# A change to a kernel

A Trainium2 kernel in raw Bass. Each change is traced through the code before it is run; then its result is given, and at the end why.

## The inputs

The reference program's inputs, by name, type and shape:

~~~text
x: float32 [8, 512, 256]
ctx_1024: float32 [8, 1024, 256]
mask_BxSxS2_bk1: bool [8, 512, 1024]
L0_xattn_Wq: float32 [256, 256]
L0_xattn_bq: float32 [256]
L0_xattn_Wk: float32 [256, 256]
L0_xattn_bk: float32 [256]
L0_xattn_Wv: float32 [256, 256]
L0_xattn_bv: float32 [256]
L0_xattn_Wo: float32 [256, 256]
L0_xattn_bo: float32 [256]
L0_ffn_Ws1: float32 [256, 1024]
L0_ffn_bs1: float32 [1024]
L0_ffn_Ws2: float32 [512, 256]
L0_ffn_bs2: float32 [256]
L0_ffn_We1: float32 [12, 256, 1536]
L0_ffn_be1: float32 [12, 1536]
L0_ffn_We2: float32 [12, 768, 256]
L0_ffn_be2: float32 [12, 256]
L0_ffn_Wr: float32 [256, 12]
L0_ffn_br: float32 [12]
~~~

## The kernel

This version passes the check below. Parts that the changes do not touch are left out, as marked.

~~~python
# ... lines 1 to 6 stand in the diff
P = 128
B, TQ, TK, D = 8, 512, 1024, 256
H, DH = 16, 16
LEFT = 2
QT = TQ // P
DT = D // P
N = B * TQ
NT = N // P
KC = 256
NPAIR = H // 2
PARTS = 4
GROUPS = H // 4
E, HS, HR = 12, 512, 768
TAU = 1.5
# ... lines 21 to 27 stand in the diff
    LEFT_OVER = ("scattered", "rows_out", "ratio", "meta_link", "meta")
    ONLY_MASKED = ("mask_loaded", "mask_ready", "negm", "odd_last", "xn2_saved")
    def __init__(self, nc, ctx, name, chunks, buffers, masked, before=None):
        self.name, self.chunks, self.buffers, self.masked = name, chunks, buffers, masked
        c = len(chunks)
        self.nc_ = c
        self.per = dict(
# ... lines 35 to 37 left out
            qstk_w=32, qs_loaded=128, kstk_w=32 * c, kz_loaded=(96 if masked else 128) * c,
            s_mm=32 * c, max_done=32 * c, negm=1, mT_mm=1, mT_ready=1, m_saved=16, m_rows=32,
            st_mm=32 * c, exp_done=32 * c, pv_mm=8 * c, oT_ready=4, oX_mm=4, rec=4, on_ready=4,
            onT_mm=2, onT_set=2, o_mm=2, res_ready=1, x1_done=2, ln2_link=2, ve2=1, rstd2=1,
# ... lines 42 to 52 stand in the diff
                                                                B - LEFT if n in self.LEFT_OVER else B)
                          for n in self.per}
    def start_ahead(self, eng):
        for n, s in self.sem.items():
            if self.ahead[n]:
                eng.sem_inc(s, self.ahead[n])
    def until(self, eng, name, count, alone=False):
        if isinstance(count, int) and count <= 0:
            return
        eng.wait_ge(self.sem[name], count + self.ahead[name])
        if alone and not isinstance(count, int):
            eng.sem_inc(self.passed, 1)
    def of(self, name, b, k):
        return b * self.per[name] + k
BANKS = 3
# ... lines 68 to 74 stand in the diff
    def sb(name, shape, dt):
        return ctx.enter_context(nc.sbuf_tensor(f"{path.name}_{name}", shape, dt))
# ... lines 77 to 85 left out
    cbuf = sb("cbuf", [P, 2, D], FP32)
# ... lines 87 to 90 left out
    NV = C if general else 2
    Qs = [sb(f"Qs{u}", [P, NPAIR, TQ], FP16) for u in range(NB)]
    Kz = [sb(f"Kz{u}", [P, NPAIR, 2, KC], FP16) for u in range(nk)]
    V = [sb(f"V{u}", [P, 2, H, 32], FP32) for u in range(NV)]
    NPT = 4 if general else 8
    PT = sb("PT", [P, NPT, TQ], FP32)
    mx = sb("mx", [P, QT, H, C], FP32)
    negm = sb("negm", [P, 2, QT, H], FP32)
# ... lines 99 to 117 left out
    if not general:
        WORDS, LASTW = TK // 4, KC // 4
# ... lines 120 to 124 left out
        worst = sb("worst", [P, WORDS], I32)
        most = sb("most", [P, 1], FP32)
        odd_row = sb("odd_row", [P, 1], FP32)
    if general:
        xn2 = sb("xn2", [P, QT, DX], FP32)
        mask8 = sb("mask8", [P, QT, TK], U8)
        maskb = sb("maskb", [P, QT, TK], BF16)
    psS = [ctx.enter_context(nc.psum_tensor(f"{path.name}_psS{i}", [P, 512], FP32)) for i in range(2)]
    psT = [ctx.enter_context(nc.psum_tensor(f"{path.name}_psT{i}", [P, 512], FP32)) for i in range(2)]
    psV = ctx.enter_context(nc.psum_tensor(f"{path.name}_psV", [P, 512], FP32))
    psM = [ctx.enter_context(nc.psum_tensor(f"{path.name}_psM{i}", [P, 512], FP32)) for i in range(BANKS)]
    qstk, kstk = scratch["qstk"], scratch["kstk"]
    x_v = io["x"].rearrange("b (t p) d -> b p t d", p=P)
    c_v = io["ctx"].rearrange("b (c t p) d -> b c p t d", p=P, t=2)
# ... lines 139 to 146 left out
    def xn2_of(b):
        return xn2 if general else keep["xn2"][:, b * QT:(b + 1) * QT, :]
    def two(b):
        return 0 if general else b % 2
    def real(b):
# ... lines 152 to 157 stand in the diff
    def _(sp):
        def until_sp(name, count):
            until(sp, name, count, alone=True)
        def load_x(b):
            until_sp("xn_ready", of("xn_ready", b, 0))
            sp.dma_start(xbuf[:], x_v[b]).then_inc(sem["x_loaded"], 16)
        def load_ctx(b, i):
            until_sp("cT_mm", of("cT_mm", b, i))
            sp.dma_start(cbuf[:], c_v[b, path.chunks[i]]).then_inc(sem["ctx_loaded"], 16)
# ... lines 167 to 170 left out
        def write_q(b):
            until_sp("qs_loaded", of("qs_loaded", b, 0))
            for part, (tile, done) in enumerate(((qh, "qh"), (ql, "ql"))):
                until_sp(done, of(done, b, DT))
                sp.dma_start(qstk[part].rearrange("(o p) q -> p o q", p=P), tile[:]).then_inc(sem["qstk_w"], 16)
        def stack_q(b):
            until_sp("qstk_w", of("qstk_w", b, 32))
            until_sp("st_mm", of("st_mm", b - NB + 1, 0))
            for j in range(2):
                for s, part in enumerate((0, 1, 0)):
                    r = 64 * j + DH * s
                    src = qstk[part].rearrange("(t j r) q -> j r t q", j=2, r=DH)
                    sp.dma_start(qs(b)[r:r + DH, :, :], src[j]).then_inc(sem["qs_loaded"], 16)
                r = 64 * j + 48
                sp.dma_start(qs(b)[r:r + 1, :, :], scratch["zero_row"][:, 0:NPAIR, :]).then_inc(sem["qs_loaded"], 16)
        def write_k(b, i):
            n = sem_per["kz_loaded"] // C
            until_sp("kz_loaded", of("kz_loaded", b, n * i))
            for part, (tile, done) in enumerate(((kh, "kh"), (kl, "kl"))):
                until_sp(done, of(done, b, i + 1))
                sp.dma_start(kstk[part].rearrange("(o p) k -> p o k", p=P), tile[:]).then_inc(sem["kstk_w"], 16)
        def stack_k(b, i):
            until_sp("kstk_w", of("kstk_w", b, 32 * (i + 1)))
            until_sp("st_mm", of("st_mm", b - NB + 1, 0))
            for j in range(2):
                for s, part in enumerate((0, 0, 1)):
                    r = 64 * j + DH * s
                    src = kstk[part].rearrange("(t j r) k -> j r t k", j=2, r=DH)
                    sp.dma_start(kz(b, i)[r:r + DH, :, j, :], src[j]).then_inc(sem["kz_loaded"], 16)
                if not general:
                    r = 64 * j + 49
                    row = scratch["kmask"][b:b + 1, path.chunks[i] * KC:(path.chunks[i] + 1) * KC]
                    sp.dma_start(kz(b, i)[r:r + MASK_ROWS, :, j, :],
                                 row.unsqueeze(1).to_broadcast([MASK_ROWS, NPAIR, KC])).then_inc(sem["kz_loaded"], 16)
        def extra_rows():
            until_sp("cleared", 1)
            for j in range(2):
                r = 64 * j + 48
                for tile in Qs:
                    sp.dma_start(tile[r:r + DH, :, :], scratch["q_rows"].unsqueeze(1).to_broadcast([DH, NPAIR, TQ]))\
                        .then_inc(sem["extras"], 16)
                for tile in Kz:
                    sp.dma_start(tile[r:r + DH, :, j, :],
                                 scratch["k_rows"].unsqueeze(1).to_broadcast([DH, NPAIR, KC])).then_inc(sem["extras"], 16)
# ... lines 215 to 223 left out
        def save_xn2(b):
            until_sp("xn2_ready", of("xn2_ready", b, 1))
            sp.dma_start(keep["xn2"][:, bass.ds(b * QT, QT), 0:D], xn2[:, :, 0:D]).then_inc(sem["xn2_saved"], 16)
        def load_words(b):
            until_sp("odd_link", of("odd_link", b, 0))
            sp.dma_start(words[:].bitcast(U8), m_v[b]).then_inc(sem["words_loaded"], 16)
            sp.dma_start(shown[:].bitcast(U8), io["mask"][b, 0, TK - KC:TK].partition_broadcast(P))\
                .then_inc(sem["words_loaded"], 16)
        if general:
            extra_rows()
            until_sp("extras", sem_per["extras"])
# ... lines 235 to 250 left out
        def slot(b):
# ... lines 252 to 259 left out
            if real(b + 3):
                load_ctx(b + 3, 0)
            if real(b + 2):
                stack_q(b + 2)
            if b >= 0 and real(b + 1):
                load_words(b + 1)
# ... lines 266 to 279 stand in the diff
        down = dict(b=0, n=0, end=0)
        across = dict(b=0, n=0, end=0, share=0, turn=0)
# ... lines 282 to 303 left out
        def transposes(what, b, src, done, reader, these=range(DT)):
# ... lines 305 to 307 left out
                    mm = nc.tensor.transpose(ps[:, t * P:(t + 1) * P], src[:, t, dt * P:(dt + 1) * P], keep["ident"][:])
# ... lines 309 to 316 left out
        def x_T(b, dt):
            until(pe, "xn_ready", of("xn_ready", b, 1))
            transposes("xT", b, xn, "xT_mm", "xT_set", [dt])
        def c_T(b, i):
            until(pe, "ctx_loaded", of("ctx_loaded", b, 16 * (i + 1)))
            ps = misc("cT", b, "cT_set", i + 1)
            for dt in range(DT):
                for t in range(2):
                    mm = nc.tensor.transpose(ps[:, dt * KC + t * P:dt * KC + (t + 1) * P],
                                             cbuf[:, t, dt * P:(dt + 1) * P], keep["ident"][:])
            mm.then_inc(sem["cT_mm"], 1)
        def q_proj(b, o):
            until(pe, "xT_set", of("xT_set", b, 2))
            ps = misc(f"Q{o}", b, "ql", o + 1)
            nc.tensor.matmul(ps[:], keep["Wq"][:, 0, o * P:(o + 1) * P], xT[:, 0, :], start=True, stop=False)
            step()
            nc.tensor.matmul(ps[:], keep["Wq"][:, 1, o * P:(o + 1) * P], xT[:, 1, :], start=False, stop=True)\
                .then_inc(sem["q_mm"], 1)
        def k_proj(b, i):
            until(pe, "cT_set", of("cT_set", b, i + 1))
            ps = misc("K", b, "kl", i + 1)
            for o in range(DT):
                if o:
                    step()
                mm = product(ps[:, o * KC:(o + 1) * KC], w_cols("Wk", o * P, P), lambda dt: cT[:, dt, :])
            mm.then_inc(sem["k_mm"], 1)
        def v_proj(b, i):
            ps = misc("V", b, "v_ready", i + 1)
            for t in range(2):
                if t:
                    step()
                mm = product(ps[:, t * D:(t + 1) * D], lambda dt: cT[:, dt, t * P:(t + 1) * P], w_cols("Wv", 0, D))
            mm.then_inc(sem["v_mm"], 1)
        def scores(b, n):
# ... lines 351 to 355 left out
            if general:
                for j in range(2):
                    mm = nc.tensor.matmul(out[:, j * KC:(j + 1) * KC], keep["negI"][:],
                                          maskb[:, t, c * KC:(c + 1) * KC], start=False, stop=(j == 1))
            mm.then_inc(sem["s_mm"], 1)
# ... lines 361 to 369 stand in the diff
                until(pe, "max_done", of("max_done", b, 32))
            else:
                until(pe, "negm", of("negm", b, 1))
            ps = misc("mT", b, "mT_ready")
            for t in range(QT):
                mm = nc.tensor.transpose(ps[0:H, t * P:(t + 1) * P], negm[:, two(b), t, :], keep["ident"][:])
# ... lines 376 to 406 left out
                mm = nc.tensor.transpose(ps[:, t * P:(t + 1) * P], oT[:, g % 2, t * P:(t + 1) * P], keep["ident"][:])
# ... lines 408 to 467 left out
        def slot(b):
# ... lines 469 to 482 left out
                    one_score_T()
                    one_score()
# ... lines 485 to 490 stand in the diff
            step()
# ... lines 492 to 510 stand in the diff
                x2_T(b - 2)
            weigh(b - 1, 7)
# ... lines 513 to 522 left out
            step()
            if real(b - 1):
# ... lines 525 to 540 stand in the diff
            if real(b - 1):
                on_T(b - 1)
# ... lines 543 to 560 left out
            rest()
            if b == B:
# ... lines 563 to 569 stand in the diff
        def copy_T(what, dst, b, dt, done):
            nc.scalar.activation(dst[:, dt, :], psM[MISC[f"{what}{dt}"]][:], ACT.Copy).then_inc(sem[done], 1)
        def set_xT(b, dt):
            until(act, "q_mm", of("q_mm", b, 0))
            until(act, "xT_mm", of("xT_mm", b, dt + 1))
            copy_T("xT", xT, b, dt, "xT_set")
        def set_cT(b, i):
            until(act, "v_mm", of("v_mm", b, i))
            until(act, "cT_mm", of("cT_mm", b, i + 1))
            nc.scalar.activation(cT[:].rearrange("p a k -> p (a k)"), psM[MISC["cT"]][:], ACT.Copy).then_inc(sem["cT_set"], 1)
        def q_high(b, o):
            until(act, "qstk_w", of("qstk_w", b, 0))
            until(act, "q_mm", of("q_mm", b, o + 1))
            nc.scalar.activation(qh[:, o, :], psM[MISC[f"Q{o}"]][:], ACT.Identity, bias=keep["bqk"][:, o:o + 1])\
                .then_inc(sem["qh"], 1)
        def k_high(b, i):
            until(act, "kstk_w", of("kstk_w", b, 32 * i))
            until(act, "k_mm", of("k_mm", b, i + 1))
            for o in range(DT):
                ins = nc.scalar.activation(kh[:, o, :], psM[MISC["K"]][:, o * KC:(o + 1) * KC], ACT.Identity,
                                           bias=keep["bqk"][:, 2 + o:3 + o])
            ins.then_inc(sem["kh"], 1)
        def max_T(b):
            until(act, "m_rows", of("m_rows", b, 0))
            until(act, "mT_mm", of("mT_mm", b, 1))
            nc.scalar.activation(mT16[:], psM[MISC["mT"]][0:H, :], ACT.Copy).then_inc(sem["mT_ready"], 1)
        def exps(b, k, these=range(4)):
            for i in these:
# ... lines 598 to 601 left out
                nc.scalar.activation(PT[:, n % NPT, :], psT[n % 2][:], ACT.Exp).then_inc(sem["exp_done"], 1)
        def out_T(b, g):
            until(act, "oX_mm", of("oX_mm", b, g - 1))
            until(act, "pv_mm", of("pv_mm", b, 2 * C * (g + 1)))
            nc.scalar.activation(oT[:, g % 2, :], psV[:], ACT.Copy).then_inc(sem["oT_ready"], 1)
# ... lines 607 to 640 left out
        def slot(b):
# ... lines 642 to 644 left out
                        exps(batch, n // 4, [n % 4])
            exp(b - 1, 23, 24)
# ... lines 647 to 667 stand in the diff
                set_x2T(b - 2, 0)
            exp(b, 1)
# ... lines 670 to 672 left out
                out_T(b - 1, 3)
            exp(b, 2, 3, 4, 5, 6, 7, 8)
# ... lines 675 to 684 stand in the diff
            exp(b, 13)
            if real(b - 1):
                set_onT(b - 1, 1)
            exp(b, 14, 15, 16)
# ... lines 689 to 695 stand in the diff
        ahead = dict(b=None, n=0, left=0)
        def one_maximum():
            if ahead["left"]:
                maximum(ahead["b"], ahead["n"])
                ahead.update(n=ahead["n"] + 1, left=ahead["left"] - 1)
        def moments(b, src, st, mom, link):
            for t in range(QT):
                ins = nc.vector.bn_stats(st[:, t, :], src[:, t, :])
            ins.then_inc(sem[link], 1)
            until(dve, link, of(link, b, 1), alone=True)
            for t in range(QT):
                ins = nc.vector.bn_aggr(mom[:, t, :], st[:, t, :])
            ins.then_inc(sem[link], 1)
        def normalise(src, mom, rs, dst):
            for t in range(QT):
                ins = nc.vector.tensor_scalar(dst[:, t, 0:D], src[:, t, :], mom[:, t, 0:1], rs[:, t:t + 1],
                                              ALU.subtract, ALU.mult)
            return ins
        def ln1_moments(b):
            until(dve, "x_loaded", of("x_loaded", b, 16), alone=True)
            moments(b, xbuf, stats, mv, "ln1_link")
        def ln1(b):
            until(dve, "rstd1", of("rstd1", b, 1))
            until(dve, "xT_mm", of("xT_mm", b, 0))
            normalise(xbuf, mv, rstd, xn).then_inc(sem["xn_ready"], 1)
        def q_low(b, o):
            until(dve, "qstk_w", of("qstk_w", b, 0))
            until(dve, "qh", of("qh", b, o + 1))
            nc.vector.scalar_tensor_tensor(ql[:, o, :], psM[MISC[f"Q{o}"]][:], keep["bqk"][:, o:o + 1], qh[:, o, :],
                                           ALU.add, ALU.subtract).then_inc(sem["ql"], 1)
        def k_low(b, i):
            until(dve, "kstk_w", of("kstk_w", b, 32 * i))
            until(dve, "kh", of("kh", b, i + 1))
            for o in range(DT):
                ins = nc.vector.scalar_tensor_tensor(kl[:, o, :], psM[MISC["K"]][:, o * KC:(o + 1) * KC],
                                                     keep["bqk"][:, 2 + o:3 + o], kh[:, o, :], ALU.add, ALU.subtract)
            ins.then_inc(sem["kl"], 1)
        def v_bias(b, i):
            until(dve, "pv_mm", of("pv_mm", b - (0 if general else NV - 1), 0))
            until(dve, "v_mm", of("v_mm", b, i + 1))
            for t in range(2):
                ins = nc.vector.tensor_tensor(vs(b, i)[:, t, :, 0:DH],
                                              psM[MISC["V"]][:, t * D:(t + 1) * D].rearrange("p (h r) -> p h r", h=H),
                                              keep["bv"][:].rearrange("p (h r) -> p h r", h=H), ALU.add)
            ins.then_inc(sem["v_ready"], 1)
# ... lines 741 to 755 left out
                                        AX.X, ALU.max, negate=True).then_inc(sem["negm"], 1)
# ... lines 757 to 787 left out
                                    keep["br"][:].unsqueeze(1).to_broadcast([P, QT, E]), ALU.add).then_inc(sem["rt_link"], 1)
        def route(b, beside=None):
# ... lines 790 to 809 left out
            ins.then_inc(sem["rt_link"], 1)
# ... lines 811 to 814 left out
        def places(b):
# ... lines 816 to 823 left out
            for k in range(2):
                ins = nc.vector.tensor_tensor(picked[:, k, :, :], place[:], keep["pick"][:, k, bass.ds(b * QT, QT), :], ALU.mult)
            ins.then_inc(sem["place_link"], 1)
# ... lines 827 to 837 left out
        def odd_keys(b):
# ... lines 839 to 844 left out
            nc.vector.tensor_tensor(diff[:, WORDS - LASTW:], sums[:, WORDS - LASTW:], shown4[:], ALU.bitwise_xor)\
                .then_inc(sem["odd_link"], 1)
# ... lines 847 to 854 stand in the diff
                until(dve, "st_mm", of("st_mm", b, 0))
                nc.vector.tensor_copy(maskb[:], mask8[:]).then_inc(sem["mask_ready"], 1)
                ln1_moments(b)
                ln1(b)
# ... lines 859 to 877 left out
        def slot(b):
            def begin(k):
                if real(b + 1):
                    ahead.update(b=b + 1, n=sum(SCORES[:k]), left=SCORES[k])
# ... lines 882 to 889 stand in the diff
            begin(0)
# ... lines 891 to 901 left out
            if real(b - 2):
# ... lines 903 to 915 stand in the diff
            if real(b - 1):
# ... lines 917 to 927 left out
            if real(b - 2):
# ... lines 929 to 939 stand in the diff
            if real(b):
# ... lines 941 to 949 left out
            if b == B - 1:
# ... lines 951 to 959 stand in the diff
        def rstd_of(b, mom, link, rs, done, half):
            until(pool, link, of(link, b, 2))
# ... lines 962 to 964 left out
            nc.gpsimd.tensor_tensor(rs[:], rs[:], keep["minus_half"][:], ALU.pow).then_inc(sem[done], 1)
        def res_bias(b):
            until(pool, "res_loaded", of("res_loaded", b, 16))
            for t in range(QT):
                ins = nc.gpsimd.tensor_tensor(xres[:, t, :], xres[:, t, :], keep["bo"][:], ALU.add)
            ins.then_inc(sem["res_ready"], 1)
        def keep_x1(b):
            until(pool, "x1_done", of("x1_done", b, 2))
            for t in range(QT):
                ins = nc.gpsimd.tensor_tensor(keep["acc"][:, bass.ds(b * QT + t, 1), :].rearrange("p o d -> p (o d)"),
                                              xres[:, t, :], keep["bs2"][:], ALU.add)
            ins.then_inc(sem["acc_done"], 1)
        def scatter(b):
            until(pool, "place_link", of("place_link", b, 5), alone=True)
            for t in range(QT):
                for k in range(2):
                    pool.indirect_dma_start(out=scratch["xs"][:, :],
                                            out_offset=bass.IndirectOffsetOnAxis(ap=pos[two(b)][:, k, t:t + 1], axis=0),
                                            in_=xn2_of(b)[:, t, :], in_offset=None, bounds_check=X_ROWS - 1)\
                        .then_inc(sem["scattered"], 16)
        def meta(b):
            rows = xn2_of(b)
# ... lines 987 to 989 left out
            nc.gpsimd.tensor_copy(rows[:, :, D + 3], keep["tok"][:, now])
            nc.gpsimd.tensor_scalar(mix[0][:], ratios[:], 1.0, None, ALU.add).then_inc(sem["meta_link"], 1)
            until(pool, "meta_link", of("meta_link", b, 1), alone=True)
            nc.gpsimd.tensor_tensor(mix[1][:], mix[0][:], keep["minus_one"][:, 0:QT], ALU.pow).then_inc(sem["meta_link"], 1)
            until(pool, "meta_link", of("meta_link", b, 2))
            nc.gpsimd.tensor_tensor(mix[2][:], ratios[:], mix[1][:], ALU.mult).then_inc(sem["meta"], 1)
            until(pool, "meta", of("meta", b, 1), alone=True)
            nc.gpsimd.tensor_copy(rows[:, :, D + 1], mix[2][:])
            nc.gpsimd.tensor_tensor(rows[:, :, D + 2], mix[1][:], mix[2][:], ALU.subtract).then_inc(sem["meta"], 1)
# ... lines 999 to 1008 left out
        def rstd1(b):
# ... lines 1010 to 1028 stand in the diff
                rstd2_(b)
                keep_x1(b)
# ... lines 1031 to 1034 left out
        def slot(b):
# ... lines 1036 to 1045 left out
            if real(b - 4) and not left_over(b - 4):
                rows_out(b - 4)
# ... lines 1048 to 1150 stand in the diff
    keep = {}
    for w, n in (("Wq", D), ("Wk", D), ("Wv", D), ("Wo", D), ("Wr", E)):
        keep[w] = sb(w, [P, DT, n], FP32)
    keep["bqk"] = sb("bqk", [P, 4], FP32)
    for v, n in (("bv", D), ("bo", D), ("bs2", D), ("br", E)):
        keep[v] = sb(v, [P, n], FP32)
    keep["ident"] = sb("ident", [P, P], FP32)
    keep["negI"] = sb("negI", [P, P], BF16)
    keep["ones16"] = sb("ones16", [P, P], FP16)
    keep["ones32"] = sb("ones32", [P, 1], FP32)
    keep["below"] = sb("below", [P, P], FP16)
    keep["region"] = sb("region", [P, E], FP32)
    keep["next_row"] = sb("next_row", [P, E], FP32)
    keep["row"] = sb("row", [P, 2, NT], FP32)
    keep["iota_i"] = sb("iota_i", [P, E], I32)
    keep["iota_e"] = sb("iota_e", [P, E], FP32)
    keep["minus_half"] = sb("minus_half", [P, QT], FP32)
    keep["acc"] = sb("acc", [P, NT, D], FP32)
    keep["xn2"] = sb("xn2", [P, NT, DX], FP32)
    keep["topf"] = sb("topf", [P, NT, 2], FP32)
    keep["tok"] = sb("tok", [P, NT], I32)
    keep["minus_one"] = sb("minus_one", [P, LEFT * QT], FP32)
# ... lines 1173 to 1176 left out
def scratch_tensors(nc):
    def dram(name, shape, dt):
        return nc.dram_tensor(name, shape, dt).ap()
    return dict(qstk=dram("qstk", [2, D, TQ], FP16), kstk=dram("kstk", [2, D, KC], FP16),
                xs=dram("expert_in", [X_ROWS, DX], FP32),
                max_rows=dram("max_rows", [H, TQ], FP16), kmask=dram("kmask_rows", [B, TK], FP16), q_rows=dram("q_rows", [DH, TQ], FP16),
                k_rows=dram("k_rows", [DH, KC], FP16), zero_row=dram("zero_row", [1, NPAIR, TQ], FP16))
NB = 256
NBT = NB // P
NBLK = (2 * N + E * (NB - 1)) // NB
REGION = N + NB
X_ROWS = E * REGION + NB
# ... lines 1189 to 1199 left out
        self.per = dict(x_loaded=16, xT_mm=1, xh=1, xl=1, h_mm=pairs, gelu=pairs, act=pairs, acth=pairs,
                        actl=pairs, y_mm=1, y_ready=1, meta_loaded=16, w_link=1, w_set=1, t_link=2, t_set=1, y_scaled=1, added=16 * NBT, row_done=1)
        self.ahead = dict(self.per, added=0)
        self.passed = ctx.enter_context(nc.semaphore(f"{name}_passed"))
        self.sem = {n: ctx.enter_context(nc.semaphore(f"{name}_{n}")) for n in self.per}
    start_ahead, until, of = Path.start_ahead, Path.until, Path.of
# ... lines 1206 to 1209 left out
def feed_forward(nc, io, keep, scratch, shared, expert):
    ctx = ExitStack()
    def sb(name, shape, dt):
        return ctx.enter_context(nc.sbuf_tensor(f"ff_{name}", shape, dt))
    def semaphore(name):
        return ctx.enter_context(nc.semaphore(f"ff_{name}"))
# ... lines 1216 to 1282 left out
    link, cleared, zeroed = semaphore("link"), semaphore("cleared"), semaphore("zeroed")
    scattered, last_ready = semaphore("scattered"), semaphore("last_ready")
# ... lines 1285 to 1291 left out
    stored = semaphore("stored")
# ... lines 1293 to 1295 left out
    def of(stage, name, m, k=0):
# ... lines 1297 to 1299 left out
    def experts(eng, before, body, piece=None):
# ... lines 1301 to 1339 left out
    block = ctx.enter_context(nc.Block())
# ... lines 1341 to 1344 left out
        def until(stage, name, count):
            stage.until(sp, name, count, alone=True)
        def load_shared(m):
            until(shared, "xT_mm", of(shared, "xT_mm", m))
            sp.dma_start(xrow[shared][:], keep["xn2"][:, bass.ds(m * NBT, NBT), 0:D]).then_inc(shared.sem["x_loaded"], 16)
# ... lines 1350 to 1405 left out
        nc.gpsimd.tensor_copy(last[:, :, D + 3], keep["tok"][:, now])
        nc.gpsimd.tensor_scalar(mix[0][:], ratio[:], 1.0, None, ALU.add).then_inc(meta_link, 1)
        pool.wait_ge(meta_link, 1)
        nc.gpsimd.tensor_tensor(mix[1][:], mix[0][:], keep["minus_one"][:], ALU.pow).then_inc(meta_link, 1)
# ... lines 1410 to 1459 left out
            mm = nc.tensor.transpose(psB[:, 72 * i:72 * i + n], b_raw[0:n, i, :], keep["ident"][0:n, 0:n])
# ... lines 1461 to 1501 left out
                mm = nc.tensor.matmul(psB[:, 256 + t * E:256 + (t + 1) * E], keep["below" if s == t else "ones16"][:],
                                      chosen[:, s, :], start=(s == 0), stop=(s == t))
# ... lines 1504 to 1508 left out
                mm = nc.tensor.matmul(psB[:, 320 + e * NBT + j:321 + e * NBT + j], passed_by[:, q, e, :], keep["ones16"][:, 0:1],
                                      start=(t == 0), stop=(q == len(LISTS) - 1 or LISTS[q + 1][0] > j))
# ... lines 1511 to 1522 left out
        for hi, lo, src in shared_parts:
# ... lines 1524 to 1534 left out
        def ffn(stage, m, gate_bias, more, beside=None):
# ... lines 1536 to 1587 left out
    def _(dve):
# ... lines 1589 to 1594 left out
        for i, (hi, lo, src) in enumerate(shared_parts):
# ... lines 1596 to 1616 left out
            nc.vector.tensor_copy(tokf[:], keep["tok"][:, 0:SEEN])
# ... lines 1618 to 1644 left out
        def ffn(stage, m, bias, more, result, beside=None):
# ... lines 1646 to 1693 left out
        def row_weights(n, j):
# ... lines 1695 to 1698 left out
            if j == 4:
                expert.until(dve, "w_link", of(expert, "w_link", n, 1), alone=True)
                expert.until(dve, "y_scaled", of(expert, "y_scaled", n), alone=True)
                nc.vector.tensor_tensor(wrow[:], eq[:], rowmeta[:, :, 1], ALU.add).then_inc(expert.sem["w_set"], 1)
# ... lines 1703 to 1708 left out
        def expert_rows(e):
            def rows(n):
                expert.until(dve, "y_scaled", of(expert, "y_scaled", n))
                for i in range(NBT):
                    ins = nc.vector.tensor_tensor(ysb[:, i, :], psY[i][:, 0:D], b2[:, bass.ds(e, 1), :].rearrange("p o d -> p (o d)"), ALU.add)
# ... lines 1714 to 1716 left out
            nc.vector.tensor_copy(e_now[:], keep["iota_e"][:, bass.ds(e, 1)])
# ... lines 1718 to 1723 left out
def xattn_moe(nc, io):
    ctx = ExitStack()
    with ctx:
        keep, scratch = keep_tensors(nc, ctx), scratch_tensors(nc)
# ... lines 1728 to 1735 stand in the diff
        feed_forward(nc, io, keep, scratch, shared, expert)
_INS = dict(x="x", ctx="ctx_1024", mask="mask_BxSxS2_bk1", Wq="L0_xattn_Wq", bq="L0_xattn_bq", Wk="L0_xattn_Wk",
            bk="L0_xattn_bk", Wv="L0_xattn_Wv", bv="L0_xattn_bv", Wo="L0_xattn_Wo", bo="L0_xattn_bo",
            Ws1="L0_ffn_Ws1", bs1="L0_ffn_bs1", Ws2="L0_ffn_Ws2", bs2="L0_ffn_bs2", We1="L0_ffn_We1",
            be1="L0_ffn_be1", We2="L0_ffn_We2", be2="L0_ffn_be2", Wr="L0_ffn_Wr", br="L0_ffn_br")
def kernel(**inputs):
# ... lines 1742 to 1746 left out
    arrays, io = {}, {}
    for short, name in _INS.items():
        a = _np.ascontiguousarray(inputs[name])
        arrays[f"in_{name}_dram"] = a
        io[short] = nc.dram_tensor(f"in_{name}_dram", a.shape, _mybir.dt.from_np(a.dtype), kind="ExternalInput").ap()
    io["out"] = nc.dram_tensor("out_0_dram", (B, TQ, D), FP32, kind="ExternalOutput").ap()
# ... lines 1753 to 1755 left out
~~~

## The check

Each version is built for the chip and then run in the instruction-level simulator with its race detector on. The run must end, and the outputs must be finite and agree with the reference within bounds. A version can fail by a data race, a semaphore race, a deadlock, NaN or inf, wrong values, a read of memory that it has not written, or a refusal by the build. The simulator fills memory that was never written with NaN and refuses most reads of bytes that still belong to an earlier tile.

## Change 1, to the kernel above

~~~diff
--- before.py
+++ after.py
@@ -1,6 +1,7 @@
 import concourse.bass as bass
 from concourse import mybir
 from contextlib import ExitStack
+import struct
 FP32, FP16, BF16 = mybir.dt.float32, mybir.dt.float16, mybir.dt.bfloat16
 I32, U32, U8 = mybir.dt.int32, mybir.dt.uint32, mybir.dt.uint8
 ALU, ACT, AX = mybir.AluOpType, mybir.ActivationFunctionType, mybir.AxisListType
@@ -21,7 +22,8 @@
 DX = D + 8
 EPS = 1e-5
 MASKED = -60000.0
-MASK_ROWS = 14
+MASK_ROWS = 15
+ONES_PAIR = struct.unpack('f', struct.pack('I', 0x3C003C00))[0]
 NEG = -1e30
 class Path:
     ONCE = ("cleared", "extras", "began")
@@ -42,11 +44,11 @@
             xn2_ready=1, xn2_saved=16, acc_done=1, x2T_mm=2, x2_set=2, r_mm=1, rt_link=5,
             picks_ready=1, rank_mm=1, place_link=5, scattered=16 * 2 * QT, rows_out=1, ratio=1, meta_link=2, meta=2,
             words_loaded=32, summed=QT - 1, odd_link=2,
-            odd_last=1, worst=1, began=1, cleared=1, extras=16 * 2 * (buffers + max(buffers, c)))
+            odd_last=1, worst=1, began=1 if masked else buffers + 1, cleared=1 if masked else buffers, extras=16 * 2 * (buffers + max(buffers, c)) if masked else 0)
         if before is None:
             self.passed = ctx.enter_context(nc.semaphore(f"{name}_passed"))
             self.sem = {n: ctx.enter_context(nc.semaphore(f"{name}_{n}")) for n in self.per}
-            self.ahead = dict(self.per, scattered=0)
+            self.ahead = {n: self.per[n] if n in self.ONLY_MASKED and n != "odd_last" else 0 for n in self.per}
         else:
             self.passed, self.sem = before.passed, before.sem
             self.ahead = {n: before.ahead[n] + before.per[n] * (0 if n in self.ONLY_MASKED else 1 if n in self.ONCE else
@@ -68,7 +70,7 @@
 MISC = dict(oX1=2, mT=0, xT0=0, xT1=1, Q0=0, Q1=2, x2T0=1, x2T1=1, oX2=1, R=0, oX3=2, V=1, cT=0, K=0, onT0=2, onT1=2, O0=1,
             rank=2, O1=0, oX0=1, odd=2)
 SCORES = (0, 4, 5, 5, 4, 5, 5, 4)
-def attention(nc, path, io, keep, scratch):
+def attention(nc, path, io, keep, scratch, stages=()):
     ctx = ExitStack()
     C, NB, general = path.nc_, path.buffers, path.masked
     sem, until, of, sem_per = path.sem, path.until, path.of, path.per
@@ -152,6 +154,18 @@
         return 0 <= b < B
     def left_over(b):
         return not general and b >= B - LEFT
+    if not general:
+        names = ["Wq", "Wk", "Wv", "Wo"]
+        raw = {w: PT[:, i, :].rearrange("p (o d) -> p o d", o=DT) for i, w in enumerate(names)}
+        kmask = PT[0:B, 4, :].bitcast(FP16)
+        mask_row = PT[0:B, 5, 0:TK // 4].bitcast(U8)
+        raw_b = PT[0:4, 6, 0:P]
+        rows = PT[0:DH, 7, :].bitcast(FP16)
+        region_i = negm[:].rearrange("p u t h -> p (u t h)").bitcast(I32)[:, 0:E]
+        raw_loaded = {w: ctx.enter_context(nc.semaphore(f"{w}_loaded")) for w in names}
+        names_of = ("bv_loaded", "row_loaded", "bias_loaded", "small", "consts", "rows_set", "kmask_set", "link", "stored",
+                    "ident_set", "w_mm", "w_set", "bias_mm", "bias_set")
+        (bv_loaded, row_loaded, bias_loaded, small, consts, rows_set, kmask_set, link, stored, ident_set, w_mm, w_set, bias_mm, bias_set) = (ctx.enter_context(nc.semaphore(f"first_{n}")) for n in names_of)
     nc.disable_value_cache = general
     block = ctx.enter_context(nc.Block())
     @block.sync
@@ -266,14 +280,45 @@
             if real(b + 2):
                 write_k(b + 2, 0)
                 stack_k(b + 2, 0)
+        def load_raw(w):
+            sp.dma_start(raw[w], io[w].rearrange("(o p) d -> p o d", p=P)).then_inc(raw_loaded[w], 16)
         load_x(0)
-        load_ctx(0, 0)
+        load_raw("Wq")
+        for i, v in enumerate(("bq", "bk")):
+            sp.dma_start(raw_b[2 * i:2 * i + 2, :], io[v].rearrange("(o p) -> o p", p=P)).then_inc(bias_loaded, 16)
+        load_raw("Wv")
+        sp.dma_start(keep["bv"][:], io["bv"].partition_broadcast(P)).then_inc(bv_loaded, 16)
+        sp.wait_ge(rows_set, 1)
+        sp.dma_start(scratch["zero_row"], rows[1:2, 512:1024].unsqueeze(1).to_broadcast([1, NPAIR, TQ])).then_inc(stored, 16)
+        sp.dma_start(scratch["q_rows"], rows[:, 0:512]).then_inc(stored, 16)
+        sp.dma_start(scratch["k_rows"], rows[:, 512:512 + KC]).then_inc(stored, 16)
+        sp.wait_ge(kmask_set, 1)
+        sp.dma_start(scratch["kmask"], kmask).then_inc(stored, 16)
+        load_x(1)
+        load_ctx(1, 0)
+        write_k(0, 0)
+        write_q(0)
+        sp.wait_ge(stored, 64)
+        until_sp("cleared", 1)
+        stack_k(0, 0)
+        stack_q(0)
+        load_raw("Wo")
+        sp.dma_start(keep["Wr"][:], io["Wr"].rearrange("(t p) e -> p t e", p=P)).then_inc(small, 16)
+        for v in ("bo", "bs2", "br"):
+            sp.dma_start(keep[v][:], io[v].partition_broadcast(P)).then_inc(small, 16)
+        load_x(2)
+        load_ctx(2, 0)
         load_words(0)
-        load_x(1)
-        extra_rows()
-        until_sp("extras", sem_per["extras"])
-        for b in range(-2, B + 1):
+        write_k(1, 0)
+        write_q(1)
+        until_sp("cleared", NB)
+        stack_k(1, 0)
+        stack_q(1)
+        load_x(3)
+        for b in range(B + 1):
             slot(b)
+        for stage in stages:
+            stage.start_ahead(sp)
     @block.tensor
     def _(pe):
         held = [None] * BANKS
@@ -361,9 +406,8 @@
         def stacks_ready(b):
             until(pe, "qs_loaded", of("qs_loaded", b + 1, 0))
             until(pe, "kz_loaded", of("kz_loaded", b + 1, 0))
-            if general or b == 0:
+            if general:
                 until(pe, "extras", sem_per["extras"])
-            if general:
                 until(pe, "mask_ready", of("mask_ready", b, 1))
         def m_T(b):
             if C == 1:
@@ -485,6 +529,7 @@
             def weigh(batch, k):
                 if real(batch):
                     weighted(batch, k)
+            ahead = b >= 0 and real(b + 2)
             begin(0)
             if real(b - 1):
                 o_X(b - 1, 1)
@@ -492,19 +537,19 @@
             if real(b):
                 m_T(b)
             step()
-            if real(b + 2):
+            if ahead:
                 x_T(b + 2, 0)
             weigh(b - 1, 5)
             step()
             rest()
             begin(1)
-            if real(b + 2):
+            if ahead:
                 x_T(b + 2, 1)
                 q_proj(b + 2, 0)
             weigh(b - 1, 6)
             rest()
             begin(2)
-            if real(b + 2):
+            if ahead:
                 q_proj(b + 2, 1)
             step()
             if real(b - 2):
@@ -525,16 +570,16 @@
                 o_X(b - 1, 3)
             rest()
             begin(4)
-            if real(b + 1):
+            if b >= 0 and real(b + 1):
                 v_proj(b + 1, 0)
             step()
             weigh(b, 1)
             step()
-            if real(b + 2):
+            if ahead:
                 c_T(b + 2, 0)
             rest()
             begin(5)
-            if real(b + 2):
+            if ahead:
                 k_proj(b + 2, 0)
             step()
             weigh(b, 2)
@@ -563,7 +608,40 @@
                 until(pe, "odd_last", 2)
                 nc.tensor.matmul(misc("odd", B - 1, "odd_last", 5 - B)[0:1, 0:1], odd_row[:], keep["ones32"][:], start=True,
                                  stop=True).then_inc(sem["odd_last"], 1)
-        for b in range(-2, B + 2):
+        def weight_T(i, out):
+            pe.wait_ge(raw_loaded[names[i]], 16)
+            if i > 1:
+                pe.wait_ge(w_set, i - 1)
+            for dt in range(DT):
+                for o in range(DT):
+                    mm = nc.tensor.transpose(out[:, dt * D + o * P:dt * D + (o + 1) * P],
+                                             raw[names[i]][:, o, dt * P:(dt + 1) * P], keep["ident"][:])
+            mm.then_inc(w_mm, 1)
+        pe.wait_ge(ident_set, 1)
+        pe.wait_ge(bias_loaded, 32)
+        nc.tensor.transpose(psV[:, 0:4], raw_b, keep["ident"][0:4, 0:4]).then_inc(bias_mm, 1)
+        weight_T(0, psT[0])
+        weight_T(1, psT[1])
+        c_T(0, 0)
+        pe.wait_ge(w_set, 2)
+        k_proj(0, 0)
+        x_T(0, 0)
+        x_T(0, 1)
+        q_proj(0, 0)
+        q_proj(0, 1)
+        weight_T(2, psT[0])
+        pe.wait_ge(w_set, 3)
+        v_proj(0, 0)
+        c_T(1, 0)
+        k_proj(1, 0)
+        x_T(1, 0)
+        x_T(1, 1)
+        q_proj(1, 0)
+        q_proj(1, 1)
+        weight_T(3, psT[1])
+        pe.wait_ge(small, 16 * 4)
+        pe.wait_ge(w_set, 4)
+        for b in range(-1, B + 2):
             slot(b)
     @block.scalar
     def _(act):
@@ -647,21 +725,22 @@
             if real(b):
                 max_T(b)
             exp(b - 1, 25)
-            if real(b + 2):
+            ahead = b >= 0 and real(b + 2)
+            if ahead:
                 set_xT(b + 2, 0)
             if real(b - 1):
                 out_T(b - 1, 2)
             exp(b - 1, 26, 27)
-            if real(b + 2):
+            if ahead:
                 set_xT(b + 2, 1)
             exp(b - 1, 28)
             if real(b - 3) and not left_over(b - 3):
                 ratio(b - 3)
             exp(b - 1, 29)
-            if real(b + 2):
+            if ahead:
                 q_high(b + 2, 0)
             exp(b - 1, 30, 31)
-            if real(b + 2):
+            if ahead:
                 q_high(b + 2, 1)
             exp(b, 0)
             if real(b - 2):
@@ -675,10 +754,10 @@
             if real(b):
                 out_T(b, 0)
             exp(b, 9)
-            if real(b + 2):
+            if ahead:
                 set_cT(b + 2, 0)
             exp(b, 10, 11, 12)
-            if real(b + 2):
+            if ahead:
                 k_high(b + 2, 0)
             if real(b - 1):
                 set_onT(b - 1, 0)
@@ -689,7 +768,34 @@
             if real(b):
                 out_T(b, 1)
             exp(b, 17, 18, 19, 20, 21, 22)
-        for b in range(-2, B + 2):
+        def set_weight(i, src):
+            act.wait_ge(w_mm, i + 1)
+            nc.scalar.activation(keep[names[i]][:].rearrange("p a d -> p (a d)"), src[:], ACT.Copy,
+                                 scale=DH ** -0.5 if names[i] == "Wq" else 1.0).then_inc(w_set, 1)
+        act.dma_start(cbuf[:], c_v[0, path.chunks[0]]).then_inc(sem["ctx_loaded"], 16)
+        act.dma_start(raw["Wk"], io["Wk"].rearrange("(o p) d -> p o d", p=P)).then_inc(raw_loaded["Wk"], 16)
+        act.dma_start(mask_row, io["mask"][:, 0, :]).then_inc(row_loaded, 16)
+        act.wait_ge(bias_mm, 1)
+        nc.scalar.activation(keep["bqk"][:, 0:2], psV[:, 0:2], ACT.Copy, scale=DH ** -0.5)
+        nc.scalar.activation(keep["bqk"][:, 2:4], psV[:, 2:4], ACT.Copy).then_inc(bias_set, 1)
+        act.wait_ge(bias_set, 1)
+        set_weight(0, psT[0])
+        set_weight(1, psT[1])
+        set_cT(0, 0)
+        k_high(0, 0)
+        set_xT(0, 0)
+        set_xT(0, 1)
+        q_high(0, 0)
+        q_high(0, 1)
+        set_weight(2, psT[0])
+        set_cT(1, 0)
+        k_high(1, 0)
+        set_xT(1, 0)
+        set_xT(1, 1)
+        q_high(1, 0)
+        q_high(1, 1)
+        set_weight(3, psT[1])
+        for b in range(-1, B + 2):
             slot(b)
     @block.vector
     def _(dve):
@@ -847,8 +953,39 @@
             until(dve, "odd_link", of("odd_link", b, 2))
             nc.vector.tensor_tensor(worst[:], worst[:], diff[:], ALU.bitwise_or).then_inc(sem["worst"], 1)
             until(dve, "worst", of("worst", b, 1))
+        def clear(u):
+            nc.vector.memset(Qs[u][:].rearrange("p t q -> p (t q)").bitcast(FP32), ONES_PAIR)
+            both = Kz[u][:].rearrange("p t j k -> p t (j k)").bitcast(FP32)
+            nc.vector.memset(both, 0.0).then_inc(sem["began"], 1)
+            until(dve, "began", u + 1)
+            nc.vector.memset(both[32:64, :, 0:KC // 2], ONES_PAIR)
+            nc.vector.memset(both[96:128, :, KC // 2:KC], ONES_PAIR).then_inc(sem["cleared"], 1)
+        if not general:
+            clear(0)
+            dve.wait_ge(row_loaded, 16)
+            nc.vector.tensor_scalar(kmask, mask_row, MASKED, None, ALU.mult).then_inc(kmask_set, 1)
+            for tile in V:
+                nc.vector.memset(tile[:, :, :, DH + 1:32], 0.0)
+                nc.vector.memset(tile[:, :, :, DH:DH + 1], 1.0)
+            ln1_moments(0)
+            ln1(0)
+            dve.wait_ge(bias_set, 1)
+            k_low(0, 0)
+            q_low(0, 0)
+            q_low(0, 1)
+            dve.wait_ge(bv_loaded, 16)
+            v_bias(0, 0)
+            ln1_moments(1)
+            clear(1)
+            ln1(1)
+            k_low(1, 0)
+            q_low(1, 0)
+            q_low(1, 1)
+            clear(2)
+            dve.wait_ge(small, 16 * 4)
+            dve.wait_ge(consts, 1)
         nc.vector.tensor_copy(keep["next_row"][:], keep["region"][:]).then_inc(sem["began"], 1)
-        until(dve, "began", 1)
+        until(dve, "began", sem_per["began"])
         if general:
             with dve.Fori(0, B) as b:
                 until(dve, "mask_loaded", of("mask_loaded", b, 16))
@@ -882,8 +1019,6 @@
             def rest():
                 while ahead["left"]:
                     one_maximum()
-            if b == -1:
-                until(dve, "cleared", 1)
             if b == B + 1:
                 until(dve, "odd_last", 3)
                 nc.vector.tensor_copy(keep["odd_i"][:], psM[MISC["odd"]][0:1, 0:1]).then_inc(sem["odd_last"], 1)
@@ -903,13 +1038,14 @@
                 ln2(b - 2)
             rest()
             begin(2)
-            if real(b + 2):
+            ahead_two = b >= 0 and real(b + 2)
+            if ahead_two:
                 q_low(b + 2, 0)
             one_maximum()
             one_maximum()
             if real(b + 3):
                 ln1_moments(b + 3)
-            if real(b + 2):
+            if ahead_two:
                 q_low(b + 2, 1)
             rest()
             begin(3)
@@ -929,11 +1065,11 @@
                 route(b - 2, one_maximum)
             rest()
             begin(5)
-            if real(b + 1):
+            if b >= 0 and real(b + 1):
                 v_bias(b + 1, 0)
             rest()
             begin(6)
-            if real(b + 2):
+            if ahead_two:
                 k_low(b + 2, 0)
             one_maximum()
             one_maximum()
@@ -951,9 +1087,7 @@
                 nc.vector.tensor_reduce(most[:], worst[:], AX.X, ALU.max).then_inc(sem["odd_last"], 1)
                 until(dve, "odd_last", 1)
                 nc.vector.tensor_scalar(odd_row[:], most[:], 0.0, None, ALU.not_equal).then_inc(sem["odd_last"], 1)
-        ln1_moments(0)
-        ln1(0)
-        for b in range(-2, B + 2):
+        for b in range(-1, B + 2):
             slot(b)
     @block.gpsimd
     def _(pool):
@@ -1010,19 +1144,38 @@
             rstd_of(b, mv, "ln1_link", rstd, "rstd1", "ve1")
         def rstd2_(b):
             rstd_of(b, mv2, "ln2_link", rstd2, "rstd2", "ve2")
+        def constants():
+            nc.gpsimd.memset(keep["minus_half"][:], -0.5)
+            nc.gpsimd.memset(keep["ident"][:], 0.0).then_inc(link, 1)
+            pool.wait_ge(link, 1)
+            nc.gpsimd.affine_select(out=keep["ident"][:], in_=keep["ident"][:], compare_op=ALU.not_equal, fill=1.0,
+                                    base=0, pattern=[[-1, P]], channel_multiplier=1).then_inc(ident_set, 1)
+            nc.gpsimd.memset(rows[:, 512:1024], 0.0)
+            nc.gpsimd.memset(rows[:, 0:512], 1.0).then_inc(link, 1)
+            pool.wait_ge(link, 2)
+            nc.gpsimd.memset(rows[0:1, 0:512], 0.0)
+            nc.gpsimd.memset(rows[0:1, 512:512 + KC], 1.0).then_inc(rows_set, 1)
+            nc.gpsimd.memset(keep["minus_one"][:], -1.0)
+            nc.gpsimd.iota(keep["tok"][:], pattern=[[P, NT]], base=0, channel_multiplier=1)
+            nc.gpsimd.iota(region_i, pattern=[[REGION, E]], base=0, channel_multiplier=0)
+            nc.gpsimd.memset(keep["ones32"][:], 1.0)
+            nc.gpsimd.memset(keep["ones16"][:], 1.0)
+            nc.gpsimd.iota(keep["iota_i"][:], pattern=[[1, E]], base=0, channel_multiplier=0).then_inc(link, 1)
+            pool.wait_ge(link, 3)
+            pool.wait_ge(ident_set, 1)
+            nc.gpsimd.affine_select(out=keep["below"][:], in_=keep["ones16"][:], compare_op=ALU.is_gt, fill=0.0,
+                                    base=0, pattern=[[1, P]], channel_multiplier=-1)
+            nc.gpsimd.tensor_copy(keep["iota_e"][:], keep["iota_i"][:])
+            nc.gpsimd.tensor_copy(keep["region"][:], region_i)
+            nc.gpsimd.tensor_scalar(keep["negI"][:], keep["ident"][:], NEG, None, ALU.mult).then_inc(consts, 1)
         if general:
             nc.gpsimd.memset(xn2[:, :, D + 4:DX], 0.0)
-        else:
-            rstd1(0)
-            nc.gpsimd.memset(worst[:], 0)
-            nc.gpsimd.memset(keep["xn2"][:, :, D + 4:DX], 0.0)
-        for tile in Kz:
-            nc.gpsimd.memset(tile[:], 0.0)
-        for tile in V:
-            nc.gpsimd.memset(tile[:, :, :, DH + 1:32], 0.0)
-            ins = nc.gpsimd.memset(tile[:, :, :, DH:DH + 1], 1.0)
-        ins.then_inc(sem["cleared"], 1)
-        if general:
+            for tile in Kz:
+                nc.gpsimd.memset(tile[:], 0.0)
+            for tile in V:
+                nc.gpsimd.memset(tile[:, :, :, DH + 1:32], 0.0)
+                ins = nc.gpsimd.memset(tile[:, :, :, DH:DH + 1], 1.0)
+            ins.then_inc(sem["cleared"], 1)
             with pool.Fori(0, B) as b:
                 rstd1(b)
                 res_bias(b)
@@ -1048,103 +1201,17 @@
             if real(b - 3) and not left_over(b - 3):
                 meta(b - 3)
                 scatter(b - 3)
-        for b in range(-2, B + 2):
+        constants()
+        rstd1(0)
+        nc.gpsimd.memset(worst[:], 0)
+        nc.gpsimd.memset(keep["xn2"][:, :, D + 4:DX], 0.0)
+        rstd1(1)
+        pool.wait_ge(small, 16 * 4)
+        for b in range(-1, B + 2):
             slot(b)
         rows_out(B - LEFT - 1)
     nc.disable_value_cache = False
     ctx.close()
-def setup(nc, ctx, io, keep, scratch, path_list):
-    inner = ExitStack()
-    def sb(name, shape, dt):
-        return inner.enter_context(nc.sbuf_tensor(f"setup_{name}", shape, dt))
-    def sem(name):
-        return ctx.enter_context(nc.semaphore(f"setup_{name}"))
-    names = ["Wq", "Wk", "Wv", "Wo"]
-    raw = [sb(f"raw{w}", [P, DT, D], FP32) for w in names]
-    raw_b = sb("raw_b", [4, P], FP32)
-    mask_row = sb("mask_row", [B, TK], U8)
-    kmask = sb("kmask", [B, TK], FP16)
-    rows = sb("rows", [DH, 1024], FP16)
-    region_i = sb("region_i", [P, E], I32)
-    psA = [inner.enter_context(nc.psum_tensor(f"setup_ps{i}", [P, 512], FP32)) for i in range(2)]
-    loaded, consts, w_mm, w_set = sem("loaded"), sem("consts"), sem("w_mm"), sem("w_set")
-    link, stored, dve_link = sem("link"), sem("stored"), sem("dve_link")
-    small = sem("small")
-    block = inner.enter_context(nc.Block())
-    @block.sync
-    def _(sp):
-        for i, w in enumerate(names):
-            sp.dma_start(raw[i][:], io[w].rearrange("(o p) d -> p o d", p=P)).then_inc(loaded, 16)
-        sp.dma_start(keep["Wr"][:], io["Wr"].rearrange("(t p) e -> p t e", p=P)).then_inc(small, 16)
-        sp.dma_start(mask_row[:], io["mask"][:, 0, :]).then_inc(small, 16)
-        for i, v in enumerate(("bq", "bk")):
-            sp.dma_start(raw_b[2 * i:2 * i + 2, :], io[v].rearrange("(o p) -> o p", p=P)).then_inc(small, 16)
-        for v in ("bv", "bo", "bs2", "br"):
-            sp.dma_start(keep[v][:], io[v].partition_broadcast(P)).then_inc(small, 16)
-        sp.wait_ge(dve_link, 1)
-        sp.dma_start(scratch["kmask"], kmask[:]).then_inc(stored, 16)
-        sp.wait_ge(consts, 1)
-        sp.dma_start(scratch["q_rows"], rows[:, 0:512]).then_inc(stored, 16)
-        sp.dma_start(scratch["k_rows"], rows[:, 512:512 + KC]).then_inc(stored, 16)
-        sp.dma_start(scratch["zero_row"], rows[1:2, 512:1024].unsqueeze(1).to_broadcast([1, NPAIR, TQ]))\
-            .then_inc(stored, 16)
-        sp.wait_ge(small, 16 * 8)
-        sp.wait_ge(stored, 64)
-    @block.gpsimd
-    def _(pool):
-        nc.gpsimd.memset(rows[:, 0:512], 1.0)
-        nc.gpsimd.memset(rows[:, 512:1024], 0.0).then_inc(link, 1)
-        pool.wait_ge(link, 1)
-        nc.gpsimd.memset(rows[0:1, 0:512], 0.0)
-        nc.gpsimd.memset(rows[0:1, 512:512 + KC], 1.0).then_inc(consts, 1)
-        nc.gpsimd.memset(keep["minus_half"][:], -0.5)
-        nc.gpsimd.memset(keep["minus_one"][:], -1.0)
-        nc.gpsimd.iota(keep["tok"][:], pattern=[[P, NT]], base=0, channel_multiplier=1)
-        nc.gpsimd.iota(region_i[:], pattern=[[REGION, E]], base=0, channel_multiplier=0).then_inc(link, 1)
-        nc.gpsimd.memset(keep["ones16"][:], 1.0)
-        nc.gpsimd.memset(keep["ones32"][:], 1.0)
-        nc.gpsimd.memset(keep["ident"][:], 0.0).then_inc(link, 1)
-        nc.gpsimd.iota(keep["iota_i"][:], pattern=[[1, E]], base=0, channel_multiplier=0).then_inc(link, 1)
-        pool.wait_ge(link, 4)
-        nc.gpsimd.affine_select(out=keep["ident"][:], in_=keep["ident"][:], compare_op=ALU.not_equal, fill=1.0,
-                                base=0, pattern=[[-1, P]], channel_multiplier=1).then_inc(consts, 1)
-        nc.gpsimd.affine_select(out=keep["below"][:], in_=keep["ones16"][:], compare_op=ALU.is_gt, fill=0.0,
-                                base=0, pattern=[[1, P]], channel_multiplier=-1)
-        nc.gpsimd.tensor_copy(keep["iota_e"][:], keep["iota_i"][:])
-        nc.gpsimd.tensor_copy(keep["region"][:], region_i[:])
-        pool.wait_ge(consts, 2)
-        nc.gpsimd.tensor_scalar(keep["negI"][:], keep["ident"][:], NEG, None, ALU.mult)
-    @block.tensor
-    def _(pe):
-        for path in path_list:
-            path.start_ahead(pe)
-        pe.wait_ge(consts, 2)
-        pe.wait_ge(loaded, 16 * 4)
-        for i in range(4):
-            if i >= 2:
-                pe.wait_ge(w_set, i - 1)
-            for dt in range(DT):
-                for o in range(DT):
-                    mm = nc.tensor.transpose(psA[i % 2][:, dt * D + o * P:dt * D + (o + 1) * P],
-                                             raw[i][:, o, dt * P:(dt + 1) * P], keep["ident"][:])
-            mm.then_inc(w_mm, 1)
-        pe.wait_ge(small, 16 * 8)
-        pe.wait_ge(w_set, 3)
-        nc.tensor.transpose(psA[0][:, 0:4], raw_b[:], keep["ident"][0:4, 0:4]).then_inc(w_mm, 1)
-    @block.scalar
-    def _(act):
-        for i, w in enumerate(names):
-            act.wait_ge(w_mm, i + 1)
-            nc.scalar.activation(keep[w][:].rearrange("p a d -> p (a d)"), psA[i % 2][:], ACT.Copy,
-                                 scale=DH ** -0.5 if w == "Wq" else 1.0).then_inc(w_set, 1)
-        act.wait_ge(w_mm, 5)
-        nc.scalar.activation(keep["bqk"][:, 0:2], psA[0][:, 0:2], ACT.Copy, scale=DH ** -0.5)
-        nc.scalar.activation(keep["bqk"][:, 2:4], psA[0][:, 2:4], ACT.Copy)
-    @block.vector
-    def _(dve):
-        dve.wait_ge(small, 16 * 8)
-        nc.vector.tensor_scalar(kmask[:], mask_row[:], MASKED, None, ALU.mult).then_inc(dve_link, 1)
-    inner.close()
 def keep_tensors(nc, ctx):
     def sb(name, shape, dt):
         return ctx.enter_context(nc.sbuf_tensor(name, shape, dt))
@@ -1728,8 +1795,7 @@
         fast = Path(nc, ctx, "fast", [TK // KC - 1], 3, False)
         whole = Path(nc, ctx, "whole", list(range(TK // KC)), 1, True, before=fast)
         shared, expert = Stage(nc, ctx, "shared", SH_PAIRS), Stage(nc, ctx, "expert", EX_PAIRS)
-        setup(nc, ctx, io, keep, scratch, [fast, shared, expert])
-        attention(nc, fast, io, keep, scratch)
+        attention(nc, fast, io, keep, scratch, [fast, shared, expert])
         odd = nc.values_load(keep["odd_i"][0:1, 0:1], min_val=0, max_val=P)
         with nc.If(odd > 0):
             attention(nc, whole, io, keep, scratch)
~~~

### Trace

1. Hunks in order.
- `struct`, `MASK_ROWS` 14→15, `ONES_PAIR`.
- `per`: began 4, cleared 3, extras 0 for fast. `ahead` for fast is zero except mask_loaded, mask_ready, negm, xn2_saved.
- `attention(..., stages)`, with aliases of PT slots 0–7 and negm, and 18 semaphores.
- sp: new prelude, slots from 0, `start_ahead` at the end.
- pe, act: preludes on psV, psT and psM; slots from -1.
- dve: `clear(u)`, V memsets and LN/low parts for batches 0 and 1; the `cleared` wait is dropped.
- pool: `constants()`, `rstd1(1)`; Kz/V clears only in general.
- `setup` removed; the call changed.

2. Aliases in PT [128, 8, 512] FP32. `raw` slots 0–3 give 2×256. `kmask` slot 4 rows 0–7 gives 1024 FP16. `mask_row` slot 5 gives 256 words = 1024 bytes. `raw_b` is [4,128], and `rows` is [16,1024] FP16. The shapes match the removed tensors, and no two overlap. `region_i` is the first 12 words of negm's 128.

3. Can an Exp overwrite an alias early? `exps` writes PT[:, n % 8] after st_mm. PE issues that after all four weight_T and the raw_b transpose. The kmask and rows reads are DMAs with `stored`; sp waits 64 (zero_row, q_rows, k_rows, kmask = 4×16) before stack_k(0), whose kz_loaded gates the scores. mask_row is read before kmask_set, which sp also waits for. Ordered. negm is written by DVE only in slots, after `dve.wait_ge(consts, 1)`; pool's read of region_i precedes that increment.

4. Stack contents. Q is all ones, then rows 64j+0..47 and 64j+48 (zero_row) are loaded; rows 49–63 stay one. K is zero, then rows 32–63 of the j=0 columns (words 0:128 of 256) and rows 96–127 of the j=1 columns are ones. stack_k overwrites 0–47 and 49..63 (15 rows), leaving row 48 at one. With 14 rows, row 63 would have kept a one; 15 closes it. Rows of the other j stay 0. A masked key gets 15·(-60000) instead of 14, both far below any score. 0x3C003C00 is two FP16 ones and a normal fp32, so the memset carries it exactly.

5. Clear counts. clear(0): began 1, wait 1; clear(1): 2; clear(2): 3; the next_row copy gives 4 and the wait is 4. `cleared` reaches 3 = NB. sp waits 1 before the batch 0 stacks and 3 before batch 1. PE no longer waits for extras in fast, but kz_loaded comes from DMAs issued after sp's `cleared` wait.

6. Does the prelude deadlock? sp: rows_set from pool, which waits on nobody there. kmask_set needs row_loaded, issued by act. load_x(1) needs xn_ready 1: dve ln1(0) needs x_loaded 16 and rstd1 1 from pool. load_ctx(1) needs cT_mm 1: PE needs ident_set, bias_loaded 32, Wq, Wk, ctx 0. k_proj(0) needs w_set 2 and cT_set 1, in act's order. write_k(0) needs kh and kl 1; dve has bias_set. write_q(0) needs two Q parts; x_T(0,0) takes bank 0 after kl 1. All proceed.

7. Batch 1. weight_T(2) waits w_set 1; act's set_weight(2) follows q_high(0,1); PE waits 3, v_proj(0) gives v_mm 1, and set_cT(1) waits v_mm 1. k_high(1) waits kstk_w 32, from write_k(0), already issued. x_T(1,1) on bank 1 needs v_ready 1: v_bias(0) follows bv_loaded, a load sp issues early. ln1(1) needs xT_mm 2 and rstd1 2. sp's load_x(2) needs xn_ready 2, and small is issued before it. write_k(1) waits kz_loaded 128 = 8 DMAs × 16. The chain moves.

8. load_x(3) waits xn_ready 3, meaning ln1(2). `ln1_moments(b + 3)` in slot -1 supplies moments(2), with x loaded by load_x(2). PE slot -1 scores batch 0 from stacks already issued. The calls to ln1(2) and rstd1(2) stand in lines left out; previously slot -1 carried them.

9. Coverage of skipped slots. sp did x 2,3, ctx 1,2, stacks 0,1 in slots -2 and -1; the prelude does the same. Whether lines 252–259 hold other work for slot -1, such as a residual load, is not shown. PE, act and dve guard the b+2 work with b >= 0, so batch 2 starts in slot 0, once. v_proj(1) is in slot 0 before c_T(2), and set_cT(2) waits v_mm 2.

10. PSUM. psT[0]: weight_T(0), act read, then weight_T(2) after w_set 1. psT[1] likewise with 2. Slots begin after w_set 4. psV is read before bias_set, ahead of w_set on act. The Trainium skill's PSUM page makes different engines in one bank × quadrant an error; each handover here has a wait. psM goes through `misc`.

11. Removed dve wait `cleared`: who now orders `worst`? Pool memsets worst, then runs rstd1(1), and dve's ln1(1) waits rstd1 = 2. By the GPSIMD page, a core takes instruction N+1 after its share of N, and completion needs all eight, so that increment covers the memset. V is now cleared on dve before v_bias, and PE waits v_ready.

12. Constants. PE waits only ident_set directly; ones16, below and ones32 are used behind dve results, and dve waited consts. Pool waits link 1 before ident, 2 before the row 0 patches, 3 plus ident_set before below and negI. Pool's bo and bs2, dve's br and PE's Wr are behind small = 64. minus_half precedes rstd1(0) by several link waits.

13. ctx_loaded now has increments from act's queue and sp's. The second is issued after cT_mm 1, which follows the wait for 16, so no early fill.

14. `ahead`. Fast waits with count ≤ 0 return; the rest are met by real increments. Whole: began 4+1, cleared 3+1, extras 0+160 = 2·5·16. Outside `ONLY_MASKED`, the other bases are fast's per-batch amounts times 8 (6 for left-overs). The four masked ones and the stages get their head start from sp, before the block ends and before any reader shown. In fast, m_T uses max_done (C == 1), not negm.

15. Could `step()` in the prelude misbehave before any `begin`? down and across start with end=0; the body is left out. Names: `rows` inside meta is local to meta. The operands are legal: DVE memsets start at partitions 0, 32 and 96; pool touches only SBUF; DMAs touch SBUF or DRAM.

16. Weighing: no printed line gives a race, a starved wait or an unwritten read. The riskiest new access is the reuse of PT and the stacks during start-up, closed by `sp.wait_ge(stored, 64)` with `until_sp("cleared", 1)` before stack_k(0). Residual risk is in unseen slot lines and `step`. The forecast is a pass.

Verdict before the run: it passes the check (chance of passing: 82 in 100).

### Result

The version passed the check.

## Why change 1 passed

A near version deadlocked:

~~~text
DeadlockException: Deadlock detected!
simulate(): machine quiescent with 7 timeline(s) still parked — deadlock:
  Core 0: DVE waits for PE, PE waits for DVE.
  The program has branches, so an instruction said to be still to come may never run.
  Core 0: DVE is stuck at I-5207 (TensorScalarPtr, kernel.py:1089): fast_odd_last (Sem166) is 1 and must be >= 2. PE I-2877 (Matmult, kernel.py:609) would add 1, but comes 67 instructions after I-2799, where PE is stuck; 3 more instructions would add to it.
[cut]
~~~

From that version to this one:

~~~diff
--- before.py
+++ after.py
@@ -45,9 +45,9 @@
             picks_ready=1, rank_mm=1, place_link=5, scattered=16 * 2 * QT, rows_out=1, ratio=1, meta_link=2, meta=2,
             words_loaded=32, summed=QT - 1, odd_link=2,
-            odd_last=1, worst=1, began=1 if masked else buffers + 1, cleared=1 if masked else buffers, extras=16 * 2 * (buffers + max(buffers, c)))
+            odd_last=1, worst=1, began=1 if masked else buffers + 1, cleared=1 if masked else buffers, extras=16 * 2 * (buffers + max(buffers, c)) if masked else 0)
         if before is None:
             self.passed = ctx.enter_context(nc.semaphore(f"{name}_passed"))
             self.sem = {n: ctx.enter_context(nc.semaphore(f"{name}_{n}")) for n in self.per}
-            self.ahead = {n: self.per[n] if n in self.ONLY_MASKED else 0 for n in self.per}
+            self.ahead = {n: self.per[n] if n in self.ONLY_MASKED and n != "odd_last" else 0 for n in self.per}
         else:
             self.passed, self.sem = before.passed, before.sem
~~~

In this version the fast path's `odd_last` must start at 0, because its head start would be given too late. `start_ahead(sp)` runs only after sp's last slot. DVE waits for `odd_last` inside its own slots, right after `tensor_reduce(most...)` adds 1. `until` adds the offset: `eng.wait_ge(self.sem[name], count + self.ahead[name])`.

The near version gave every `ONLY_MASKED` name an offset, `odd_last` among them. Its wait for count 1 therefore became the printed "is 1 and must be >= 2". The reduce had supplied the 1. PE's matmul, which would add another, comes 67 instructions beyond PE's own stuck point, and the message reports DVE and PE waiting on each other. sp's end-of-stream increment had evidently not arrived; likely sp was held in its slots by work that DVE still owed.

`and n != "odd_last"` makes the offset 0, so the reduce alone meets the wait. The old `setup` gave the offsets on PE before attention began, so the same offset did no harm there. This rule comes from the code and the message.

The other differing line, `extras ... if masked else 0`, has not been run on its own. With 192 carried into `whole`, its wait would be 352, while `extra_rows()` there supplies 160.

On a chip. No chip run of this version is shown, and a pass in the simulator leaves that open.

The trace in hindsight. The forecast was right. Step 14 comes closest to the deciding point: it states that fast waits are "met by real increments" and that only "the four masked ones and the stages" get the late head start. It never names `odd_last` or traces its wait against the place of `start_ahead`, so the main risk is closed only in general terms. It does recount extras correctly as 0+160, which closes the second differing line.

Steps 8, 9 and 15 rest partly on left-out lines: `ln1(2)` and `rstd1(2)`, other sp work in slot -1, and the body of `step`. The pass settles these doubts for the simulator's run. Step 16 picks the `PT` reuse as the riskiest place; the near run shows that the offsets were at least as delicate.

To carry over. When semaphore head starts move from before a block to the end of one engine's stream, check every offset name for a wait inside that block, and check that totals carried to the next path match increments actually made.
